# A change to a kernel

A Trainium2 kernel in raw Bass. Each change is traced through the code before it is run; then its result is given, and at the end why.

## The inputs

The reference program's inputs, by name, type and shape:

~~~text
L0_attn_a_hidden_states: float32 [2, 1024, 512]
L0_attn_a_Wq: float32 [512, 512]
L0_attn_a_Wc: float32 [512, 64]
L0_attn_a_Wk: float32 [64, 512]
L0_attn_a_Wv: float32 [64, 512]
L0_attn_a_Wo: float32 [512, 512]
L0_attn_b_w_attn: float32 [512, 1536]
L0_attn_b_b_attn: float32 [1536]
L0_attn_b_w_proj: float32 [512, 512]
L0_attn_b_b_proj: float32 [512]
L0_ffn_lora_A: float32 [8, 16, 512]
L0_ffn_lora_B: float32 [8, 512, 16]
L0_ffn_W: float32 [512, 512]
L0_ffn_bias: float32 [512]
L0_ffn_lora_weights: float32 [8]
~~~

## The kernel

This version passes the check below. Parts that the changes do not touch are left out, as marked.

~~~python
from contextlib import ExitStack
import itertools
import numpy as np
import concourse.bass as bass
from concourse import mybir
ALU = mybir.AluOpType
ACT = mybir.ActivationFunctionType
AX = mybir.AxisListType
BF16 = mybir.dt.bfloat16
F32 = mybir.dt.float32
F32R = mybir.dt.float32r
P = 128
B, S, D = 2, 1024, 512
# ... lines 14 to 18 left out
CHUNK = 512
NC = T // CHUNK
TPC = CHUNK // P
KC = D // P
# ... lines 23 to 29 left out
NEG = -1e30
# ... lines 31 to 37 left out
PAIR = 2
ROW_TILE = P // PAIR
# ... lines 40 to 113 left out
class Early:
    def __init__(self, nc, ctx, tag, causal, consts, ready, ps_m, rows, stores, pieces_early):
        self.pieces, self.stores = pieces_early, stores
        attention_plan(self, nc, ctx, tag, causal, consts, ready, ps_m, rows)
def attention_plan(early, nc, ctx, tag, causal, consts, ready, ps_m, rows_of_maxima):
# ... lines 119 to 122 left out
    for qh in range(2):
        last = (4 * (qh + 1)) if causal else 8
        for kt in range(last - (2 if causal else 0)):
            units.append((qh, [block(qh, kt)]))
        if causal:
            (_, _, _, at), (kt, off, n, _) = wide, narrow = block(qh, last - 2), block(qh, last - 1)
            units.append((qh, [wide, (kt, off, n, at - n)]))
    NU = len(units)
    pieces = []
    for qh in range(2):
        for pair in range(GH // PAIR):
            for qt in range(4 * qh, 4 * qh + 4):
                for half in range(2):
                    n = min(CHUNK, P * (qt + 1) - CHUNK * half) if causal else CHUNK
                    if n > 0:
                        pieces += [(pair, e, qt, half, n) for e in reversed(range(PAIR))]
    NPC = len(pieces)
    PPU = 4
    NPH = sum(qt < 4 for _, _, qt, _, _ in pieces)
    AHEAD = 48 if causal else 44
    columns = [sum(n for _, _, n, _ in blocks) for _, blocks in units]
    before_unit = [2 * round(NPC * sum(columns[:u]) / sum(columns) / 2) for u in range(NU + 1)]
    AT_ONCE = early.pieces == NPC
# ... lines 146 to 178 left out
    def sb(name, shape, dt):
        return ctx.enter_context(nc.sbuf_tensor(f"{tag}_{name}", shape, dt))
    def sem(name):
        return ctx.enter_context(nc.semaphore(f"{tag}_{name}"))
    slots = list(ready)
    mxp, negm, cparts, cturned = rows_of_maxima
    if causal:
        masks = sb("masks", [P, CHUNK + 2 * P + ROW_TILE], BF16)
        mask_of_query = masks[:, 0:CHUNK]
        mask_of_key = masks[:, CHUNK:CHUNK + 2 * P].rearrange("p (a n) -> p a n", a=2)
        half_ident = masks[:, CHUNK + 2 * P:]
# ... lines 190 to 200 left out
    def pool_maxima(pool):
        def split(columns):
            return columns.rearrange("p (e n) -> p e n", e=PAIR)
# ... lines 204 to 213 left out
    def sync_maxima(sp):
        def shift_rows(g, j, qh):
            sp.wait_ge(piece_taken, turned_item(g, qh) + 1)
            for tile in range(PAIR):
                row, n = ROW_TILE * tile + crow, TURNED // PAIR
                sp.dma_start(slots[j].q[row:row + SHIFT_ROWS, qh, :, :].rearrange("w n t -> w (n t)").rearrange(
# ... lines 220 to 224 left out
    def tensor_maxima(pe):
        def maxima(g, j, i):
            pair, e, qt, half, keys = pieces[i]
            if i == 0:
                if j >= READY:
                    pe.wait_ge(rows_set[j], SETS)
                    pe.wait_ge(first_loaded[j], K_LOAD)
                elif g:
                    slots[j].wait_loaded(pe)
                wait_past(pe, qk_loaded[j], loads(g) * LOAD - (K_LOAD if j >= READY else 0))
            wait_past(pe, piece_taken, item(g, i) + (1 - MXB))
            row = ROW_TILE * e
            q = slots[j].q[row:row + crow, qt // 4, pair, qt % 4 * P:(qt % 4 + 1) * P]
            k = slots[j].k[row:row + crow, pair, half * CHUNK:half * CHUNK + keys]
            pe.matmul(ps_m[:, bank_of(g, i), 0:keys], q, k, start=True, stop=True).then_inc(piece_ready, 1)
        def turn_maxima(g, qh):
            pe.wait_ge(parts_ready, g * 2 + (qh + 1))
            pe.wait_ge(piece_taken, turned_item(g, qh) + (1 - MXB))
            pe.matmul(ps_m[0:TURNED, turned_bank(g, qh), 0:P],
                      cparts[:, :, :, :].rearrange("p e w n -> p (e w n)").bitcast(F32),
                      consts["ident"][:, :], start=True, stop=True).then_inc(piece_ready, 1)
        def ahead(s, j, lo, hi):
            for x in range(lo, hi):
                past, i = divmod(x, NPC)
                g, slot = s + past, (j + past) % SLOTS
                if g < NG:
                    maxima(g, slot, i)
# ... lines 252 to 254 left out
    def vector_maxima(dve):
        def reduce_piece(g, i):
            pair, e, qt, half, keys = pieces[i]
# ... lines 258 to 284 left out
    def early_shares(parts):
        pairs = early.pieces // PAIR
        return [PAIR * (pairs * n // parts) for n in range(parts + 1)]
    def early_pool(pool):
        parts_of_maxima = pool_maxima(pool)
        for qh in range(2):
            if (NPH, NPC)[qh] <= early.pieces:
                parts_of_maxima(0, qh)
    def early_sync(sp):
        if causal:
            sp.dma_start(masks[:, :], consts["masks_d"]).then_inc(masks_loaded, 16)
    def early_shift(sp, qh):
        if AT_ONCE if qh else NPH + PPU <= early.pieces:
            sync_maxima(sp)(0, 0, qh)
    def early_tensor(pe):
        ahead, turn_maxima = tensor_maxima(pe)
        def pieces_from(lo, hi):
            if lo == 0:
                slots[0].wait_loaded(pe)
# ... lines 304 to 324 left out
    assert 0 < early.pieces <= min(AHEAD, NPC) and early.pieces % PAIR == 0
    early.shares, early.pool, early.sync, early.shift = early_shares, early_pool, early_sync, early_shift
    early.tensor, early.vector, early.banks = early_tensor, early_vector, ps_m
    def run(scale, q_d, k_d, v_d, o_d, z_d, alibi_d, ones_d, more, output, late, to_split, to_add):
        with ExitStack() as run_ctx:
            def sb(name, shape, dt):
                return run_ctx.enter_context(nc.sbuf_tensor(f"{tag}_{name}", shape, dt))
            def sem(name):
                return run_ctx.enter_context(nc.semaphore(f"{tag}_{name}"))
            slots.extend(more)
            for n in range(SLOTS - READY - len(more)):
                slots.append(Slot(sb(f"slot_qk{n}", [P, Slot.QK_WORDS], F32R),
# ... lines 337 to 339 left out
            ps_s = run_ctx.enter_context(nc.psum_tensor(f"{tag}_ps_s", [P, 4, CHUNK], F32))
# ... lines 341 to 354 left out
            def _(pool):
                early.stores.wait(pool, B)
                for g in range(READY, SLOTS):
                    slots[g].clear(pool, cleared[g])
                pool.wait_ge(cleared[READY], 1)
                slots[READY].load_k(pool, k_d, READY, alibi_d, first_loaded[READY])
                parts_of_maxima = pool_maxima(pool)
                if NPH > early.pieces:
                    parts_of_maxima(0, 0)
                if NPC > early.pieces:
                    parts_of_maxima(0, 1)
                for g in range(READY + 1, SLOTS):
# ... lines 367 to 369 left out
                    slots[g].load_k(pool, k_d, g, alibi_d, first_loaded[g])
# ... lines 371 to 392 left out
            def _(sp):
                shift_rows = sync_maxima(sp)
                def load(g, j):
                    slots[j].load_q(sp, q_d, g, qk_loaded[j])
                    slots[j].load_k(sp, k_d, g, alibi_d, qk_loaded[j])
                    slots[j].load_v(sp, v_d, g, v_loaded[j])
# ... lines 399 to 421 left out
                        load(s + (SLOTS - 1), (j + SLOTS - 1) % SLOTS)
                    store(s, 0)
                    if ahead:
                        shift_rows(s + 1, (j + 1) % SLOTS, 0)
                    store(s, 1)
                early.stores.wait(sp, B)
                def begin(g):
                    sp.wait_ge(cleared[g], 1)
                    slots[g].set_rows(sp, ones_d, rows_set[g])
                    slots[g].load_q(sp, q_d, g, qk_loaded[g])
                    slots[g].load_v(sp, v_d, g, v_loaded[g])
                if NPH + PPU > early.pieces:
                    shift_rows(0, 0, 0)
                begin(READY)
                for s in range(NG):
                    step(s, s % SLOTS, ahead=s + 1 < NG, loads=0 < s < NG - SLOTS + 1)
            @block.tensor
            def _(pe):
                ahead, _ = tensor_maxima(pe)
                def add_mask(to, mask, row):
                    tile = slice(row, row + ROW_TILE)
                    for half in range(2):
                        pe.matmul(to[:, half * ROW_TILE:(half + 1) * ROW_TILE], mask[tile, half, :],
                                  half_ident[tile, :], start=(half == 0), stop=False, skip_group_check=True)
                def scores(s, j, u, pair, e):
                    qh, blocks = units[u]
                    if u == first_of[qh] and pair == 0 and e == 0:
                        pe.wait_ge(shift_loaded, s * (2 * SHIFT) + SHIFT * (qh + 1))
                    if e == 0:
                        wait_past(pe, exp_done, s * NT + (2 * u + pair - 1))
                    row = ROW_TILE * e
                    to = ps_s[:, PAIR * pair + e, :]
                    for kt, off, n, at in blocks:
                        k = slots[j].k[row:row + rows, pair, kt * P:(kt + 1) * P]
                        q = slots[j].q[row:row + rows, qh, pair, off:off + n]
                        diagonal = causal and P * kt >= CHUNK * qh
                        if diagonal:
                            add_mask(to[:, at:at + P], mask_of_key, row)
                        mm = pe.matmul(to[:, at:at + n], k, q, start=not diagonal, stop=True, skip_group_check=diagonal)
                    if e == PAIR - 1:
                        mm.then_inc(score_ready, 1)
                def values(s, j, u, part):
                    qh, blocks = units[u]
                    (kt, off, n, at) = blocks[0]
                    if n == CHUNK:
                        ranges = [(kt, off + part * CHUNK // 2, CHUNK // 2, at + part * CHUNK // 2)]
                    else:
                        ranges = blocks if part else []
                    pe.wait_ge(exp_done, s * NT + (2 * u + 2))
                    if u == 0 and part == 0:
                        wait_past(pe, v_loaded[j], loads(s) * 16)
                    if u == first_of[qh] and part == 0:
                        wait_past(pe, out_copied, 2 * s + qh)
                    for kt, off, n, at in ranges:
                        last = part == 1 and u == last_of[qh] and (kt, off, n, at) == ranges[-1]
                        for h in range(GH):
                            mm = pe.matmul(ps_o[VW * h:VW * (h + 1), off:off + n],
                                           slots[j].v[:, kt, VW * h:VW * (h + 1)],
                                           p_sb[:, (2 * u + h // 2) % NP, h % 2, at:at + n],
                                           start=(u == first_of[qh] and part == 0), stop=last)
                    if part:
                        mm.then_inc(pv_done, 1)
                def values_behind(s, u, part):
                    if u:
                        values(s, s % SLOTS, u - 1, part)
                    elif s and not causal:
                        values(s - 1, (s - 1) % SLOTS, NU - 1, part)
                def half_unit(s, j, u, pair, lo, hi):
                    scores(s, j, u, pair, 0)
                    ahead(s, j, lo, min(lo + 1, hi))
                    scores(s, j, u, pair, 1)
                    ahead(s, j, min(lo + 1, hi), hi)
                def step(s, j):
                    for u in range(NU):
                        lo, hi = AHEAD + before_unit[u], AHEAD + before_unit[u + 1]
                        cut = lo + PAIR * ((hi - lo + PAIR) // (2 * PAIR))
                        half_unit(s, j, u, 0, lo, cut)
                        values_behind(s, u, 0)
                        half_unit(s, j, u, 1, cut, hi)
                        values_behind(s, u, 1)
# ... lines 502 to 513 stand in the diff
            def _(act):
                def copy_out(s, qh):
                    act.wait_ge(pv_done, s * NU + (last_of[qh] + 1))
                    wait_past(act, out_stored[qh], s * output.STORES)
                    act.activation(o_sb[:, qh, :], ps_o[:, :], ACT.Copy).then_inc(out_copied, 1)
                def step(s):
                    for u, (qh, blocks) in enumerate(units):
                        off = min(at for _, _, _, at in blocks)
                        wait_past(act, pv_done, s * NU + (u - 1))
                        for pair in range(2):
                            act.wait_ge(score_ready, s * NT + (2 * u + pair + 1))
                            act.activation(p_sb[:, (2 * u + pair) % NP, :, off:CHUNK],
                                           ps_s[:, 2 * pair:2 * pair + 2, off:CHUNK], ACT.Exp,
                                           scale=scale).then_inc(exp_done, 1)
                        if u == last_of[0] + 1:
                            copy_out(s, 0)
                        if u == 0 and s and not causal:
                            copy_out(s - 1, 1)
                    if causal or s == NG - 1:
                        copy_out(s, 1)
                early.stores.wait(act, B)
                for s in range(NG):
                    step(s)
            @block.vector
            def _(dve):
                ahead, _ = vector_maxima(dve)
                ahead(0, early.pieces, AHEAD)
                for s in range(NG):
                    ahead(s, AHEAD, AHEAD + NPC)
                    if s == NG - 3:
                        output.reciprocals(dve, 0)
                for c in range(2):
                    output.scale(dve, c)
                    if output.split:
                        output.low(dve, c)
    early.run = run
def bank_plan(tasks, last):
    place, uses = {}, [0] * BANKS
    for n, task in enumerate(tasks):
        in_turn = n if n < len(tasks) - last else n - (len(tasks) - last)
        bank = in_turn % (BANKS if n < len(tasks) - last else BANKS - EARLY_BANKS)
        place[task] = (bank, uses[bank], n)
        uses[bank] += 1
    return place, uses
EARLY_BANKS = 3
class Banks:
    def __init__(self, nc, ctx, tag, tasks, early=None, last=0):
        self.place, self.uses = bank_plan(tasks, last)
        self.done = 0
        assert len(self.place) == len(tasks)
        own = BANKS - (EARLY_BANKS if early else 0)
        ps = ctx.enter_context(nc.psum_tensor(f"{tag}_ps", [P, own, CHUNK], F32))
        self.ps = [ps[:, b, :] for b in range(own)]
        if early:
            self.ps += [early.banks[:, b, :] for b in range(EARLY_BANKS)]
        self.filled = ctx.enter_context(nc.semaphore(f"{tag}_filled"))
        self.drained = [ctx.enter_context(nc.semaphore(f"{tag}_drained{b}")) for b in range(BANKS)]
    def wait_left(self, pe):
        for b in range(BANKS - EARLY_BANKS, BANKS):
            pe.wait_ge(self.drained[b], self.uses[b])
    def out(self, task):
        return self.ps[self.place[task][0]]
    def wait_empty(self, pe, task):
        bank, before, _ = self.place[task]
        if before:
            pe.wait_ge(self.drained[bank], before)
    def wait_full(self, e, task):
        e.wait_ge(self.filled, self.place[task][2] + 1)
    def wait_drained(self, e, task):
        bank, before, _ = self.place[task]
        e.wait_ge(self.drained[bank], before + 1)
    def fill(self, task):
        assert self.place[task][2] == self.done, task
        self.done += 1
        return self.filled
    def drain(self, task):
        return self.drained[self.place[task][0]]
PARTS = 4
def store_parts(sp, q_d, k_d, c, i, parts, sem):
    b, half = c // 2, c % 2
# ... lines 594 to 613 left out
def split_products(pe, out, lhs, rhs, pieces, between=None, before_piece=None):
    steps = [(kc, a, b) for kc in range(pieces) for a, b in ((0, 0), (0, 1), (1, 0))]
# ... lines 616 to 622 left out
class Norm:
    def __init__(self, nc, ctx, tag, x_sb, consts, xn_memory=None):
        def sb(name, shape):
            return ctx.enter_context(nc.sbuf_tensor(f"{tag}_{name}", shape, F32))
        def sem(name):
            return ctx.enter_context(nc.semaphore(f"{tag}_{name}"))
        self.x_sb, self.minus_half = x_sb, consts["minus_half"]
# ... lines 630 to 639 left out
    def vector(self, dve, nth, c, turned=None):
        base = nth * 2 * TPC
        for t in range(TPC):
            dve.bn_stats(self.stats[:, t, :], self.x_sb[:, c * TPC + t, :]).then_inc(self.steps, 1)
# ... lines 644 to 651 left out
        for t in range(TPC):
            dve.tensor_scalar(self.xn[:, t, :], self.x_sb[:, c * TPC + t, :], self.mv[:, t, 0:1],
# ... lines 654 to 667 left out
def project_a(nc, env, first, early):
    x_sb, w, consts = env["x_sb"], env["w"], env["consts"]
# ... lines 670 to 672 left out
    for c in range(NC):
# ... lines 674 to 676 left out
        order += [("rotated", c, m) for m in range(KC)]
        order += turn_tasks[c + 1] if c + 1 < NC else []
        order += [("q", c, 1), ("q", c, 2), ("rotated", c, KC), ("rotated", c, KC + 1), ("q", c, 3),
                  ("rotated", c, KC + 2), ("rotated", c, KC + 3)]
# ... lines 681 to 688 left out
    with ExitStack() as ctx:
        def sb(name, shape, dt=F32):
            return ctx.enter_context(nc.sbuf_tensor(f"pa_{name}", shape, dt))
        def sem(name):
            return ctx.enter_context(nc.semaphore(f"pa_{name}"))
        banks = Banks(nc, ctx, "pa", order, early, len(order) - order.index(("latent", NC - 1)))
        norm = Norm(nc, ctx, "pa", x_sb, consts, env["ffn_xn"])
# ... lines 696 to 699 left out
        xnt = sb("xnt", [P, 2, KC, CHUNK], F32R)
        xnt_low = sb("xnt_low", [P, 2, KC, CHUNK], F32R)
        wq_high, wq_low = sb("wq_high", [P, KC, D], F32R), env["wq_low"]
# ... lines 703 to 729 left out
        def _(sp):
            for name in ("ident", "minus_half"):
                sp.dma_start(consts[name][:, :], env["ins"][name]).then_inc(consts_loaded, 16)
            for c in range(NC):
                sp.dma_start(x_sb[:, c * TPC:(c + 1) * TPC, :],
# ... lines 735 to 751 left out
            late = [
# ... lines 753 to 755 left out
                (env["ones"], env["ins"]["ones"]),
                (env["alibi"], env["ins"]["alibi"]),
# ... lines 758 to 778 left out
                            sp.wait_ge(late_loaded, 16 * (len(late) + 1))
                        for share in (2 * i, 2 * i + 1):
                            if share < PT:
                                first.load_share(sp, share, 0, env["qa_d"], env["ka_d"], env["va_d"], None, env["ones"])
                    if c == 0 and i == 0:
                        for dst, src in late:
                            sp.dma_start(dst, src).then_inc(late_loaded, 16)
                        sp.dma_start(w["bqk"][:, :], env["b_attn"][0:2 * D].rearrange("(m p) -> p m", p=P),
                                     allow_slow_non_contiguous=True).then_inc(late_loaded, 16)
            sp.wait_ge(late_loaded, 16 * (len(late) + 1))
        @block.tensor
        def _(pe):
            ident = consts["ident"]
            early_maxima, _ = early.tensor(pe)
            pe.wait_ge(consts_loaded, CONSTS)
            pe.wait_ge(lora_loaded, 16 * (KC + 2))
            for ot in range(KC):
                mm = pe.transpose(banks.out("loraB")[:, ot * P:(ot + 1) * P], lora_b[:, ot, :], ident[:, :])
            mm.then_inc(banks.fill("loraB"), 1)
            banks.wait_drained(pe, "loraB")
            pe.wait_ge(w_loaded, 16)
            for kc in range(KC):
                out = banks.out(("fold", kc))
                for ot in range(KC):
                    pe.matmul(out[:, ot * P:(ot + 1) * P], w_raw[:, ot, kc * P:(kc + 1) * P], ident[:, :],
                              start=(ot == 0), stop=False, skip_group_check=True)
                mm = pe.matmul(out, lora_a[:, kc * P:(kc + 1) * P], lora_bt[:, :], start=False, stop=True,
                               skip_group_check=True)
                mm.then_inc(banks.fill(("fold", kc)), 1)
            norm.transposes(pe, banks, 0, turn_tasks[0], ident)
            pe.wait_ge(attn_loaded, 64)
            pe.wait_ge(w_split, 2)
            pe.wait_ge(table_loaded, 48)
            for c in range(NC):
                def rotated(i):
                    task = ("rotated", c, i)
                    banks.wait_empty(pe, task)
                    banks.wait_drained(pe, plain_task(c, i))
                    pe.matmul(banks.out(task), rot[:, :], plain(i),
                              start=True, stop=True).then_inc(banks.fill(task), 1)
                x_parts = [lambda kc: xnt[:, c % 2, kc, :], lambda kc: xnt_low[:, c % 2, kc, :]]
                def query(m, between=None):
                    task = ("q", c, m)
                    banks.wait_empty(pe, task)
                    cols = slice(m * P, (m + 1) * P)
                    split_products(pe, banks.out(task), [lambda kc: wq_high[:, kc, cols], lambda kc: wq_low[:, kc, cols]],
                                   x_parts, KC, between).then_inc(banks.fill(task), 1)
                task = ("latent", c)
                banks.wait_empty(pe, task)
                split_products(pe, banks.out(task)[0:LATENT, :], [lambda kc: wc_high[:, kc, :], lambda kc: wc_low[:, kc, :]],
                               x_parts, KC, None, lambda kc: banks.wait_drained(pe, turn_tasks[c][kc])
                               ).then_inc(banks.fill(task), 1)
                query(0)
                banks.wait_drained(pe, ("latent", c))
                for m in range(KC):
                    task = ("k", c, m)
                    banks.wait_empty(pe, task)
                    pe.matmul(banks.out(task), w["k"][:, m * P:(m + 1) * P], latent[:, c % 2, :],
                              start=True, stop=True).then_inc(banks.fill(task), 1)
                for t in range(TPC):
                    task = ("v", c, t)
                    banks.wait_empty(pe, task)
                    pe.matmul(banks.out(task), latent[:, c % 2, t * P:(t + 1) * P], w["v"][:, :],
                              start=True, stop=True).then_inc(banks.fill(task), 1)
                for i in range(KC):
                    rotated(i)
                if c + 1 < NC:
                    norm.transposes(pe, banks, c + 1, turn_tasks[c + 1], ident)
                last = c == NC - 1
                def maxima(lo, hi):
                    if last:
                        early_maxima(PAIR * lo, PAIR * hi)
                if last:
                    banks.wait_left(pe)
                query(1, lambda half: maxima(0, half))
                query(2, lambda half: maxima(1 + half, 2 + half))
                maxima(3, 4)
                rotated(KC)
                rotated(KC + 1)
                query(3, lambda half: maxima(4 + half, 5 + half))
# ... lines 859 to 865 stand in the diff
                banks.wait_full(act, task)
                act.activation(dst, banks.out(task), ACT.Copy).then_inc(banks.drain(task), 1)
            def copy_plain(c, i):
                if c:
                    act.wait_ge(roped_ready, (c - 1) * PT + i + 1)
                copy(plain(i), plain_task(c, i))
            def high(c, i):
                n = c * PT + i
                if n >= PARTS:
                    act.wait_ge(parts_stored[n % PARTS], stored_counts(n // PARTS))
                act.wait_ge(roped_ready, n + 1)
                act.activation(parts[:, n % PARTS, 0, :], roped[:, n % MIX, :], ACT.Copy).then_inc(high_ready, 1)
            def turned(c, pieces):
                if c < NC:
                    for kc in pieces:
                        banks.wait_full(act, turn_tasks[c][kc])
                        act.activation(xnt[:, c % 2, kc, :], banks.out(turn_tasks[c][kc]),
                                       ACT.Copy).then_inc(x_high_ready, 1)
            act.wait_ge(attn_loaded, 64)
            act.activation(wq_high[:, :, :], w["q"][:, :, :], ACT.Copy).then_inc(w_high_ready, 1)
            act.activation(wc_high[:, :, :], w["c"][:, :, :], ACT.Copy).then_inc(w_high_ready, 1)
            def chunk_begun(c):
                banks.wait_full(act, ("latent", c))
                act.activation(latent[:, c % 2, :], banks.out(("latent", c))[0:LATENT, :],
                               ACT.Copy).then_inc(banks.drain(("latent", c)), 1)
                copy_plain(c, KC)
            for kc in range(KC):
                copy(w["eff"][:, kc, :], ("fold", kc))
            turned(0, range(KC))
            act.wait_ge(ones_set, 1)
            chunk_begun(0)
            for c in range(NC):
                for i in range(KC):
                    copy_plain(c, i)
                for t in range(TPC):
                    n = c * TPC + t
                    if n >= 2:
                        act.wait_ge(v_stored[n % 2], 16 * (n // 2))
                    task = ("v", c, t)
                    banks.wait_full(act, task)
                    act.activation(vt[:, n % 2, :, 0:DH], banks.out(task).rearrange("p (h d) -> p h d", d=DH),
                                   ACT.Copy).then_inc(banks.drain(task), 1)
                high(c, 0)
                for i in range(1, KC):
                    high(c, i)
                    if i == 1:
                        turned(c + 1, (0, 1))
                    if i == 2:
                        turned(c + 1, (2, 3))
                        copy_plain(c, KC + 1)
                copy_plain(c, KC + 2)
                copy_plain(c, KC + 3)
                high(c, KC)
                for i in range(KC + 1, PT):
                    high(c, i)
                    if i == KC + 1 and c + 1 < NC:
                        chunk_begun(c + 1)
        @block.gpsimd
        def _(pool):
            pool.memset(vt[:, :, :, :], 1.0).then_inc(ones_set, 1)
            first.clear(pool, first.cleared)
            def times_cos(c, i):
                n = c * PT + i
                if n >= MIX:
                    pool.wait_ge(roped_ready, n - MIX + 1)
                if n == 0:
                    pool.wait_ge(table_loaded, 48)
                banks.wait_drained(pool, plain_task(c, i))
                at = (c % 2) * CHUNK
                pool.tensor_tensor(by_cos[:, n % MIX, :], plain(i), cos[:, at:at + CHUNK],
                                   ALU.mult).then_inc(cos_ready, 1)
            pool.wait_ge(consts_loaded, CONSTS)
            norm.gpsimd(pool, 0)
            for n, (whole, high, low) in enumerate(((w["q"], wq_high, wq_low), (w["c"], wc_high, wc_low))):
                pool.wait_ge(w_high_ready, n + 1)
                pool.tensor_tensor(low[:, :, :], whole[:, :, :], high[:, :, :].bitcast(F32), ALU.subtract).then_inc(w_split, 1)
            norm.gpsimd(pool, 1)
            for c in range(NC):
                for i in range(PT):
                    if i == KC + 2 and c + 2 < NC:
# ... lines 946 to 949 left out
        def _(dve):
            early_maxima, _ = early.vector(dve)
            def rope(c, i):
                n = c * PT + i
                task = ("rotated", c, i)
# ... lines 955 to 973 left out
            def turned_low(c):
                for kc, task in enumerate(turn_tasks[c]):
                    dve.wait_ge(x_high_ready, c * KC + kc + 1)
                    dve.tensor_tensor(xnt_low[:, c % 2, kc, :], banks.out(task), xnt[:, c % 2, kc, :].bitcast(F32),
# ... lines 978 to 1002 left out
            early_maxima(8 * PAIR, early.pieces)
class Output:
    def __init__(self, nc, ctx, tag, o_d, z_d, rz_d, o_memory=None, sums=None, parts_memory=None):
        def sb(name, shape):
            return ctx.enter_context(nc.sbuf_tensor(f"{tag}_{name}", shape, F32))
        def sem(name):
            return ctx.enter_context(nc.semaphore(f"{tag}_{name}"))
# ... lines 1010 to 1074 left out
def output_and_ffn(nc, env, tag, output, w_out, nxt, w_eff, early, first=None, second=None):
    x_sb, w, consts = env["x_sb"], env["w"], env["consts"]
# ... lines 1077 to 1095 left out
    with ExitStack() as ctx:
        def sb(name, shape, dt=F32):
            return ctx.enter_context(nc.sbuf_tensor(f"{tag}_{name}", shape, dt))
        def sem(name):
            return ctx.enter_context(nc.semaphore(f"{tag}_{name}"))
        banks = Banks(nc, ctx, tag, order, early, KC + PT + TPC if nxt else 0)
        if nxt:
            cuts = early.shares(2 * (PT + TPC))
        f_norm = Norm(nc, ctx, tag + "_f", x_sb, consts, env["ffn_xn"] if nxt else None)
# ... lines 1105 to 1112 left out
        if nxt:
            q_norm = Norm(nc, ctx, tag + "_q", x_sb, consts)
# ... lines 1115 to 1131 left out
        def _(sp):
# ... lines 1133 to 1140 left out
            for k in range(STEPS):
# ... lines 1142 to 1145 left out
                if not nxt and 0 <= c < NC:
                    for t in range(TPC):
                        banks.wait_drained(sp, ("f", c, t))
                        row = (c * TPC + t) * P
                        sp.dma_start(env["out"][row:row + P, :], x_sb[:, c * TPC + t, :]).then_inc(out_stored, 16)
# ... lines 1151 to 1182 left out
        def _(pe):
            ident = consts["ident"]
            if nxt:
                early_maxima, finish = early.tensor(pe)
            def between(c, product):
                def maxima(half):
                    at = 2 * product + half
                    early_maxima(cuts[at], cuts[at + 1])
                return maxima if c == NC - 1 else None
# ... lines 1192 to 1244 left out
        def _(act):
            def turned(xnt, tasks):
                for kc, task in enumerate(tasks):
                    banks.wait_full(act, task)
                    act.activation(xnt[0][:, kc, :], banks.out(task),
                                   ACT.Copy).then_inc(turned_high if len(xnt) > 1 else banks.drain(task), 1)
# ... lines 1251 to 1273 left out
        def _(pool):
            for k in range(STEPS):
# ... lines 1276 to 1278 left out
                if k < NC:
                    f_norm.gpsimd(pool, k)
                    for t in range(TPC):
                        tile = x_sb[:, k * TPC + t, :]
# ... lines 1283 to 1295 left out
        def _(dve):
            def residual(kind, c, tiles=range(TPC)):
                for t in tiles:
                    task, tile = (kind, c, t), x_sb[:, c * TPC + t, :]
# ... lines 1300 to 1319 left out
            def turned_low(xnt, nth, tasks):
                for kc, task in enumerate(tasks):
                    dve.wait_ge(turned_high, nth * KC + kc + 1)
                    dve.tensor_tensor(xnt[1][:, kc, :], banks.out(task), xnt[0][:, kc, :].bitcast(F32),
                                      ALU.subtract).then_inc(banks.drain(task), 1)
            if nxt:
                early_maxima, finish = early.vector(dve)
            output.reciprocals(dve, 1)
            for k in range(STEPS):
                if nxt and k == 2:
                    dve.wait_ge(ones_set, 1)
                if k < NC:
                    residual("o", k, range(TPC - 1))
                if fast and 0 <= k - 1 < NC:
                    turned_low(f_xnt, k - 1, f_turns[k - 1])
                if k < NC:
                    residual("o", k, [TPC - 1])
                if nxt and 0 <= k - 2 < NC:
                    turned_low(q_xnt, k - 2, q_turns[k - 2])
                if k < NC:
                    f_norm.vector(dve, k, k, k and (lambda: banks.wait_full(dve, f_turns[k - 1][-1])))
                if 2 <= k + 1 < NC:
                    output.scale(dve, k + 1)
                    if fast:
                        output.low(dve, k + 1)
                c = k - 1
                if 0 <= c < NC:
                    residual("f", c)
                    if nxt:
                        q_norm.vector(dve, c, c, c and (lambda: banks.wait_full(dve, q_turns[c - 1][-1])))
                if nxt and k == 1:
                    for kc in range(KC):
                        dve.wait_ge(w_high_ready, kc + 1)
                        dve.tensor_tensor(w_qkv[1][:, kc, :], w_whole[kc], w_qkv[0][:, kc, :].bitcast(F32),
                                          ALU.subtract).then_inc(w_split, 1)
                c = k - 2
                if nxt and 0 <= c < NC:
                    def maxima(places):
                        for at in places:
                            if c == NC - 1 and at < 2 * (PT + TPC):
                                early_maxima(cuts[at], cuts[at + 1])
                    maxima((0, 1))
                    for i in range(PT + TPC):
                        maxima((2 * i + 2,))
                        if i < PT:
                            low(c, i)
                        else:
                            value(c, i - PT)
                        maxima((2 * i + 3,))
            if nxt:
                finish()
def build(nc, ins, out):
    env = {
        "x": ins["L0_attn_a_hidden_states"].rearrange("b s d -> (b s) d"),
        "out": out.rearrange("b s d -> (b s) d"),
        "Wq": ins["L0_attn_a_Wq"], "Wc": ins["L0_attn_a_Wc"], "Wk": ins["L0_attn_a_Wk"],
        "Wv": ins["L0_attn_a_Wv"], "Wo": ins["L0_attn_a_Wo"],
        "w_attn": ins["L0_attn_b_w_attn"], "b_attn": ins["L0_attn_b_b_attn"],
        "w_proj": ins["L0_attn_b_w_proj"], "b_proj": ins["L0_attn_b_b_proj"],
        "lora_A": ins["L0_ffn_lora_A"], "lora_B": ins["L0_ffn_lora_B"], "W": ins["L0_ffn_W"],
        "bias": ins["L0_ffn_bias"], "lora_weights": ins["L0_ffn_lora_weights"],
        "cos": ins["cos"], "sin": ins["sin"], "rot": ins["rot"], "ins": ins,
        "ones": nc.dram_tensor("ones_rows", [SHIFT_ROWS, GH // PAIR * S], F32).ap(),
        "alibi": nc.dram_tensor("alibi_rows", [NG * PAIR * ALIBI_ROWS, GH // PAIR * S], F32).ap(),
    }
    for a in "ab":
        env[f"q{a}_d"] = nc.dram_tensor(f"q{a}_parts", [2, 2 * B * D, CHUNK], F32).ap()
        env[f"k{a}_d"] = nc.dram_tensor(f"k{a}_parts", [2, B * D, S], F32).ap()
        env[f"v{a}_d"] = nc.dram_tensor(f"v{a}_tokens", [B * P, 8 * H * VW], F32).ap()
        env[f"o{a}_d"] = nc.dram_tensor(f"o{a}_sums", [B * D, S], F32).ap()
        env[f"z{a}_d"] = nc.dram_tensor(f"z{a}_sums", [2, B * H, CHUNK], F32).ap()
        env[f"rz{a}_d"] = nc.dram_tensor(f"z{a}_reciprocals", [2, B * H, CHUNK], F32).ap()
    with ExitStack() as ctx:
        def sb(name, shape, dt=F32):
            return ctx.enter_context(nc.sbuf_tensor(name, shape, dt))
        env["x_sb"] = sb("x_sb", [P, TILES, D])
        env["w"] = {
            "o": sb("w_o", [P, KC, D]), "eff": sb("w_eff", [P, KC, D]),
            "proj": sb("w_proj", [P, KC, D]), "bqk": sb("b_qk", [P, 2 * KC]), "bv": sb("b_v", [P, D]),
            "bias": sb("b_ffn", [P, D]), "bproj": sb("b_proj", [P, D]),
# ... lines 1400 to 1406 stand in the diff
        def at_here():
            return (nc.sbuf_base + 31) // 32 * 32
        ffn_at = at_here()
        ffn_memory = sb("ffn_memory", [P, Slot.QK_WORDS])
        second_qk = also("second_qk", ffn_at, Slot.QK_WORDS)
        env["ffn_xn"] = ffn_memory[:, 0:TPC * D].rearrange("p (t d) -> p t d", t=TPC)
        env["ffn_xnt"] = ffn_memory[:, TPC * D:].rearrange("p (k t) -> p k t", k=KC)
        env["wq_low"] = second_qk[:, TPC * D:].rearrange("p (k n) -> p k n", k=KC)
        slot_at = at_here()
        env["slot_memory"] = sb("slot_memory", [P, Slot.QK_WORDS + Slot.V_WORDS])
        slot_v = env["slot_memory"][:, Slot.QK_WORDS:]
        o_at = at_here()
        env["o_memory"] = sb("o_memory", [P, Slot.QK_WORDS])
        v_memory = sb("v_memory", [P, Slot.V_WORDS])
        slot_qk = also("slot_qk", slot_at, Slot.QK_WORDS)
        first = Slot(slot_qk, slot_v, False)
        second_v = sb("second_v", [P, Slot.V_WORDS])
        second_b = Slot(second_qk, second_v[:, :], True)
        env["a_sums"] = second_v[:, :].rearrange("p (a t) -> p a t", a=2)
        env["latent"] = second_v[0:LATENT, :].rearrange("p (a t) -> p a t", a=2)
        third_b = Slot(slot_qk, slot_v, True)
        env["first_qk"], env["second_qk"] = also("o_qk", o_at, Slot.QK_WORDS), second_qk
        first_b = Slot(env["first_qk"], v_memory[:, :], True)
        first.count_loads(nc, ctx, "first_a")
        first_b.count_loads(nc, ctx, "first_b")
        second_b.count_loads(nc, ctx, "second_b")
        ps_m = ctx.enter_context(nc.psum_tensor("ps_m", [P, EARLY_BANKS, CHUNK], F32))
        rows = (sb("mxp", [P, 2, 4 * GH, 2]), sb("negm", [P, 4 * GH]),
                sb("cparts", [P, PAIR, SHIFT_ROWS, 4 * GH // PAIR], F32R), sb("cturned", [SHIFT_ROWS * 4 * GH, P]))
        early_a = Early(nc, ctx, "a", False, consts, [first], ps_m, rows, Stores(nc, ctx, "a"), 24)
        early_b = Early(nc, ctx, "b", True, consts, [first_b, second_b], ps_m, rows, Stores(nc, ctx, "b"), 48)
        with ExitStack() as weights:
            w = env["w"]
            for name, shape in (("q", [P, KC, D]), ("c", [P, KC, LATENT]), ("k", [LATENT, D]), ("v", [LATENT, D])):
                w[name] = weights.enter_context(nc.sbuf_tensor(f"w_{name}", shape, F32))
            project_a(nc, env, first, early_a)
        with ExitStack() as both:
            output = Output(nc, both, "out_a", env["oa_d"], env["za_d"], env["rza_d"], env["o_memory"], env["a_sums"])
            early_a.run(DH ** -0.5, env["qa_d"], env["ka_d"], env["va_d"],
                        env["oa_d"], env["za_d"], None, env["ones"], [], output,
                        [(env["w"]["o"][:, :, :], env["Wo"].rearrange("(k p) n -> p k n", p=P))], [], [])
            output_and_ffn(nc, env, "mid", output, [env["w"]["o"]], True, [env["w"]["eff"]], early_b, first_b, second_b)
        with ExitStack() as both:
            output = Output(nc, both, "out_b", env["ob_d"], env["zb_d"], env["rzb_d"],
                            parts_memory=[second_qk, slot_qk])
            split = {name: [both.enter_context(nc.sbuf_tensor(f"w_{name}_{part}", [P, KC, D], F32R))
                            for part in ("high", "low")] for name in ("proj", "eff")}
            early_b.run(1.0 / DH, env["qb_d"], env["kb_d"], env["vb_d"],
                        env["ob_d"], env["zb_d"], env["alibi"], env["ones"], [third_b], output,
                        [(env["w"]["proj"][:, :, :], env["w_proj"].rearrange("(k p) n -> p k n", p=P))],
                        [(env["w"][name], *split[name]) for name in ("proj", "eff")],
                        [(env["x_sb"][:, n, :], env["w"]["bproj"][:, :]) for n in range(TILES)])
            output_and_ffn(nc, env, "fin", output, split["proj"], False, split["eff"], early_b)
def in_parts(x):
    bits = x.view(np.uint32)
    high = ((bits + np.uint32(0x7FF) + ((bits >> np.uint32(12)) & np.uint32(1))) & np.uint32(0xFFFFF000)).view(np.float32)
    return high, (x - high).astype(np.float32)
def shape_constants():
    inv_freq = (1.0 / np.float32(10000.0) ** (np.arange(0, DH, 2, dtype=np.float32) / np.float32(DH))).astype(np.float32)
    freqs = np.arange(S, dtype=np.float32)[:, None] * inv_freq
    angle = np.concatenate([freqs, freqs], axis=-1).T
    rot = np.zeros((P, P), np.float32)
    for i in range(P):
        if i % DH < DH // 2:
            rot[i + DH // 2, i] = -1.0
        else:
            rot[i - DH // 2, i] = 1.0
    row, column = (np.arange(P) % ROW_TILE)[:, None], np.arange(P)[None, :]
    masks = [np.zeros((P, CHUNK - P)), np.where(column > np.arange(P)[:, None], NEG, 0.0)]
    masks += [np.where(column > row + half * ROW_TILE, NEG, 0.0) for half in range(2)]
    masks = np.concatenate(masks + [np.where(row == np.arange(ROW_TILE)[None, :], 1.0, 0.0)], axis=1)
    base = 2 ** (-2 ** (-(np.log2(H) - 3)))
    slopes = (base ** np.arange(1, H + 1, dtype=np.float32)).astype(np.float32)
    ramp = (slopes[:, None] * np.float32(DH) * np.arange(S, dtype=np.float32)[None, :]).astype(np.float32)
    parts = np.stack(in_parts(ramp), axis=1)
    alibi = parts.reshape(GPB, GH // PAIR, PAIR, ALIBI_ROWS, S).transpose(0, 2, 3, 1, 4).reshape(-1, GH // PAIR * S)
    return {
        "cos": np.tile(np.cos(angle), (P // DH, 1)).astype(np.float32),
        "sin": np.tile(np.sin(angle), (P // DH, 1)).astype(np.float32),
        "rot": rot,
        "ident": np.eye(P, dtype=np.float32),
        "minus_half": np.full((P, 8), -0.5, np.float32),
        "masks": masks.astype(np.dtype("bfloat16")),
# ... lines 1490 to 1495 left out
def kernel(**inputs):
# ... lines 1497 to 1501 left out
    arrays, ins = {}, {}
    for name, a in host.items():
        arrays[f"in_{name}"] = a
        ins[name] = nc.dram_tensor(f"in_{name}", a.shape, mybir.dt.from_np(a.dtype), kind="ExternalInput").ap()
    out = nc.dram_tensor("out", (B, S, D), F32, kind="ExternalOutput").ap()
    build(nc, ins, out)
    r = run_bass_kernel_spmd(nc, [arrays], core_ids=[0])
    return r.results[0]["out"]
~~~

## The check

Each version is built for the chip and then run in the instruction-level simulator with its race detector on. The run must end, and the outputs must be finite and agree with the reference within bounds. A version can fail by a data race, a semaphore race, a deadlock, NaN or inf, wrong values, a read of memory that it has not written, or a refusal by the build. The simulator fills memory that was never written with NaN and refuses most reads of bytes that still belong to an earlier tile.

## Change 1, to the kernel above

~~~diff
--- before.py
+++ after.py
@@ -502,12 +502,13 @@
                     if causal or s == NG - 1:
                         values(s, j, NU - 1, 0)
                         values(s, j, NU - 1, 1)
-                def keep_clock(columns):
-                    x = consts["x"]
-                    pe.matmul(ps_s[:, 2 * PAIR - 1, 0:columns], x[:, 0:P], x[:, 0:columns], start=True, stop=True)
+                def keep_clock():
+                    pe.matmul(ps_s[:, 2 * PAIR - 1, :], slots[0].k[:, 0, 0:P], slots[0].q[:, 0, 0, :],
+                              start=True, stop=True)
                 for i in range(early.pieces, AHEAD, PAIR):
                     ahead(0, 0, i, min(i + PAIR, AHEAD))
-                    keep_clock(CHUNK // 2)
+                    keep_clock()
+                    keep_clock()
                 for s in range(NG):
                     step(s, s % SLOTS)
             @block.scalar
@@ -859,7 +860,17 @@
                 maxima(6, 7)
                 rotated(KC + 2)
                 rotated(KC + 3)
-                maxima(7, early.pieces // PAIR)
+                def keep_clock(times):
+                    spare = ("rotated", c, KC)
+                    if last:
+                        banks.wait_drained(pe, spare)
+                        for n in range(times):
+                            pe.matmul(banks.out(spare), wq_high[:, 0, 0:P], xnt[:, c % 2, 0, :], start=True, stop=True)
+                maxima(7, 8)
+                keep_clock(12)
+                for n in range(8, early.pieces // PAIR):
+                    maxima(n, n + 1)
+                    keep_clock(2)
         @block.scalar
         def _(act):
             def copy(dst, task):
@@ -1400,7 +1411,7 @@
         }
         consts = env["consts"] = {
             "ident": sb("ident", [P, P]), "minus_half": sb("minus_half", [P, 8]),
-            "masks_d": ins["masks"], "x": env["x_sb"][:, 0, :],
+            "masks_d": ins["masks"],
         }
         def also(name, memory_at, words):
             return nc.alloc_sbuf_tensor_at(name, [P, words], F32R, offset=memory_at)
~~~

### Trace

1. The hunks, in order.
   - Tensor part of `run`: `keep_clock` drops `consts["x"]`. It now multiplies `slots[0].k[:, 0, 0:P]` by `slots[0].q[:, 0, 0, :]` into all 512 columns of `ps_s` bank 3, and is called twice per trip.
   - Tensor part of `project_a`: the closing `maxima(7, early.pieces // PAIR)` becomes `maxima(7, 8)`, twelve spare matmuls, then single pairs with two spare matmuls each. The spare matmuls write the bank of `("rotated", c, KC)` and read `wq_high` and `xnt`.
   - `build`: `"x"` leaves `consts`. No semaphore or allocation is added.

2. Removed name. The only printed use of `consts["x"]` was the old `keep_clock`, now gone. Nothing printed still needs the key.

3. Pieces in `project_a`. For layer a, `early.pieces` is 24, so there are 12 pairs. The old call covered pairs 7 to 11. The new code covers 7, then 8, 9, 10, 11. The order is the same, and each `early_maxima(PAIR * lo, PAIR * hi)` is guarded by `last`. `maxima` and `keep_clock` both do nothing for c = 0. The count agrees.

4. Does the spare bank still belong to anybody? `banks.wait_drained(pe, spare)` waits for the bank's drain count after the rotated task, so its reader has finished. The tail tasks rotate over `BANKS - EARLY_BANKS` = 5 banks. From `("rotated", c, KC)` the printed order is KC, KC+1, `q 3`, KC+2, KC+3, which makes five consecutive tasks on five different banks. None of the later four lands on the spare bank. Lines 681 to 688 may append to `order`, but the PE code shows no fill after `rotated(KC + 3)`. No other engine touches that bank during the spare matmuls, so there is no collision.

5. Can that wait hang? It comes after all fills of chunk 1 and after `maxima(7, 8)`, so PE has already issued everything the drain of KC depends on. The vector engine's `early_maxima(8 * PAIR, early.pieces)` for pairs 8 to 11 stands at its end, so it does not stand ahead of the drain. The rope lines in between are left out. Nothing printed closes a cycle.

6. Operands of the spare matmul. `wq_high` and `xnt` are both F32R tiles. `wq_high` was written by ACT before `w_split`, which PE waited for. `xnt[:, 1, 0, :]` was written by ACT before its low part drained the turn task, and `split_products` waits for that drain. ACT does not overwrite it, since `turned(c + 1, ...)` is skipped for c + 1 = `NC`. This hunk closes.

7. Back to the first hunk: when does its loop run? In layer b `early.pieces` is 48 and `AHEAD` is 48, so there are no trips. In layer a it is 24 against 44, so i = 24, 26, ..., 42: ten trips and twenty spare matmuls.

8. The output. `ps_s[:, 3, :]` is 2 KiB, one bank. Its first real user is `scores` with pair 1, e 1, with `start=True`. The same queue issues that after the spare matmuls, and the Trainium skill, on its TensorE page, says matmuls start and complete in program order. ACT reads bank 3 only after `score_ready`, so the write is ordered.

9. The inputs. The slice takes all 128 partitions of query half 0, pair 0. The maxima take only `row:row + crow` with `row = ROW_TILE * e`, so they stay below partition `crow` in each 64-row tile. What sits from `crow` up? `shift_rows` gives it: `row, n = ROW_TILE * tile + crow, ...` and then `sp.dma_start(slots[j].q[row:row + SHIFT_ROWS, qh, :, :]...`. The rows at `crow` and above in both tiles are therefore a DMA destination that PE now reads as well.

10. Is that DMA live during the loop? `GH` is 4, since `values` uses `h // 2` over two pairs. For layer a the first half gives 2 pairs × 4 query tiles × 2 halves × 2 = 32 pieces, so `NPH` is 32. `NPH + PPU` = 36 exceeds 24, so `early_shift` skips half 0 and `run` issues `shift_rows(0, 0, 0)` on sync, with j = 0 and qh = 0. It targets slot 0 and query half 0, all pairs: the very bytes of the new read.

11. What holds the DMA back? `sp.wait_ge(piece_taken, turned_item(g, qh) + 1)`, that is, until the turned maxima of half 0 have been taken from their bank. Where PE issues `turn_maxima(0, 0)` lies in left-out lines 252 to 254, but a bound is available. In `step(0, 0)` the first call is `scores` with u = 0, which does `pe.wait_ge(shift_loaded, ... SHIFT * (qh + 1))` before any further `ahead`. The turn must thus be issued inside the opening loop, no later than the `ahead` call with i = 42; otherwise the passing code would stop for ever.

12. Run the trips. At i = 24 the two spare matmuls precede the turn, and in-order completion puts them before it and hence before the DMA. The guards on half 0 suggest the turn comes around piece 36. From there the vector engine can raise `piece_taken`, sync passes its wait, and the DMA writes the rows at `crow` and above. PE goes on with trips up to i = 42, two spare matmuls each. Even if the turn came in the last `ahead`, two `keep_clock()` calls follow it.

13. Does any wait order those later reads with the DMA? `keep_clock` carries no wait and no increment. Its neighbours wait on `piece_taken` for their own bank. That count says nothing of `shift_loaded`, which PE first waits for in `scores`, after the loop. In the other direction sync waits only on `piece_taken`, which no spare matmul raises. The DMA's write and the matmul's read have no edge either way. The Trainium skill's overview says engines are independent and unsynchronized access to one memory is a real hazard.

14. Were those rows written before the first trip? `first.clear(pool, first.cleared)` may zero them, but the Slot lines are left out. This stays open and ranks lower.

15. Forecast: the `project_a` hunk closes. The spare matmuls in `run` read the shift rows of slot 0 while sync's DMA may write them. That is present on every schedule, since at least two spare matmuls follow the turn unordered. A data race between PE and the shift DMA on `slots[0].q` is expected, with an unwritten read of those rows as the lesser possibility.

Verdict before the run: it fails with a data race (chance of passing: 6 in 100).

### Result

The version failed with a data race.

~~~text
RaceCondition: Single-core race (core 0)
WRITE(slot_qk_50) without proper synchronization with prior op READ(slot_qk_50) which is PE instruction #465, but this WRITE is only synchronized with PE instructions through #459. The current op is SDMA packets on HWDGE queue of SP (qSPDynamicHW) engines 0,1 (#105 on engine 0).
Prior Instruction I-2444 :  PE Matmult out=[dt.float32@a_ps_s_set+1536:[[2048, 128], [1, 512]]] in=[dt.float32r@slot_qk_50_set:[[4096, 128], [1, 512]], dt.float32r@slot_qk_50_set+2048:[[4096, 128], [1, 128]]] start_tensor_calc=True stop_tensor_calc=True tile_size=(128, 128) tile_position=(0, 0) 
Current Instruction I-1888 :  SP DMACopy wait:S[a_piece_taken]>=37 out=[dt.float32@slot_qk_50_set+253952:[[4096, 2], [128, 8], [1, 128]]] in=[dt.float32@cturned_set:[[128, 16], [1, 1], [1, 128]]] queue=qSPDynamicHW mode=Copy oob_is_err=True cce_op=AluOpType.bypass single_packet=False ant_dge_precooked=False  update:S[a_shift_loaded]+=16
  Fil
~~~

## Trying a fix

Step 13 found it: PE #465 is a `keep_clock` read of `slots[0].q` half 0. I-1888 is `shift_rows(0, 0, 0)`, whose `a_piece_taken` >= 37 covers PE only through #459. The repair feeds the moving operand from `k`, outside that write. The message's tail is cut.

~~~diff
--- before.py
+++ after.py
@@ -504,5 +504,5 @@
                         values(s, j, NU - 1, 1)
                 def keep_clock():
-                    pe.matmul(ps_s[:, 2 * PAIR - 1, :], slots[0].k[:, 0, 0:P], slots[0].q[:, 0, 0, :],
+                    pe.matmul(ps_s[:, 2 * PAIR - 1, :], slots[0].k[:, 0, 0:P], slots[0].k[:, 0, 0:CHUNK],
                               start=True, stop=True)
                 for i in range(early.pieces, AHEAD, PAIR):
~~~

Both operands now lie in slot 0's `k`, which the shift DMA never writes. The failing run already read all its partitions for 128 columns without complaint, and the maxima use the same 512 columns. Shapes, matmul count and output bank stay. The remaining risks are the left-out Slot lines, where some rows of the wider columns might be set late, and the reload of slot 0, likely held until its scores are done. Both look small. Chance of passing: 91 in 100.

The patched version passed the check.

The pass confirms that moving the operand to `k` removes the race and that those rows of `k` may be read; the patched version was not run on a chip. It cures the fault without a new wait. Given up is only `q` as the moving operand. The `project_a` hunk passed only together with this one and is not proven alone.

## Why change 1 failed

The rule that decides the case, from the message and the code: a DMA write needs a wait covering another engine's earlier reads of those bytes. PE's queue order places the spare matmuls among PE's own instructions only. The kernel before the change read `consts["x"]`, outside the slot, so no shift copy could meet its spare matmuls.

On a chip the product is discarded: `scores` overwrites `ps_s` bank 3 with `start=True` before ACT reads it, and a read cannot alter the DMA's data. Only the checker objects (not run on a chip).

The trace in hindsight. Steps 9 to 13 decided it and hold. Step 5 speaks of chunk 1 as the last chunk, but `b, half = c // 2, c % 2` with `B` = 2 gives four chunks, so the last is chunk 3; its conclusion does not change. Step 12 placed the turn around piece 36 from guards, since the lines issuing it are left out; the message's 37 agrees with it. Step 10 inferred `GH` = 4, which agrees with that count. The lesser fault of step 14, an unwritten read of the q rows, was not reported before the race. The patched version's spare matmuls no longer read those q rows, and their read of `k` on all 128 partitions passed. The trace did not ask whether the discarded product makes the race harmless on a chip.

To carry over. When a dummy matmul gets new operands, compare every partition and column it reads with later writes to that tile by DMAs and other engines, and check that each overlapping write waits for a completion that covers the last dummy read. The check asks for this even if the product is discarded.
